# A change to a kernel

A Trainium2 kernel in raw Bass. Each change is traced through the code before it is run; then its result is given, and at the end why.

## The inputs

The reference program's inputs, by name, type and shape:

~~~text
x: float32 [16, 256, 256]
ctx_1024: float32 [16, 256, 256]
mask_BxS2_bk1: bool [16, 256]
L0_attn_A: float32 [64, 64]
L0_attn_Bm: float32 [256, 64]
L0_attn_W_imp: float32 [256, 64]
L0_attn_W_router: float32 [64, 256]
L0_attn_compress: float32 [64, 256, 128]
L0_attn_K: float32 [8192, 128]
L0_attn_V: float32 [8192, 256]
L0_xattn_Wq: float32 [256, 1024]
L0_xattn_Wkv: float32 [256, 2048]
L0_xattn_Wo: float32 [1024, 256]
L0_xattn_bo: float32 [256]
L0_ffn_controller: float32 [256, 32, 4]
L0_ffn_f1: float32 [256, 32, 4, 32]
L0_ffn_bias: float32 [32, 4, 32]
L0_ffn_f2: float32 [32, 4, 32, 256]
~~~

## The kernel

This version passes the check below. Parts that the changes do not touch are left out, as marked.

~~~python
from contextlib import ExitStack
import numpy as np
import concourse.bass as bass
from concourse import mybir
F32 = mybir.dt.float32
F32R = mybir.dt.float32r
U32 = mybir.dt.uint32
U8 = mybir.dt.uint8
ALU = mybir.AluOpType
ACT = mybir.ActivationFunctionType
AX = mybir.AxisListType.X
P = 128
B, S, D = 16, 256, 256
KT = D // P
TT = S // P
SD = 64
NC = 64
R = 128
NK = 8192
TOPK = 8
STW = 1024
H, DH = 16, 64
INNER = H * DH
NP = H // 2
GT = 32
SLOTS = 128
F = 32
NG = B * S // GT
NT = B * S // P
NQ = SLOTS // 4
RAD = 16
EPS = 1e-5
K_SCALE = float(R) ** -0.5
A_SCALE = float(DH) ** -0.5
E_LO, E_HI = float(np.exp(np.float32(-5.0))), float(np.exp(np.float32(5.0)))
PRE_PE = {k: n + 1 for n, k in enumerate(("scan1", "scan2", "hproj", "imp_pe", "impT_pe", "nw_pe", "nws_pe"))}
PRE_DVE = {k: n + 1 for n, k in enumerate(("scan1_evac", "scan2_evac", "hm_evac", "imp_max", "imp_sm", "uw_done",
                                           "nw_evac", "nd_done"))}
CB = 512
CH = 2048
NCH = NK // CH
PER = CH // CB
SCORES = NK // CB
NEX = 6
U = 4
NX = 6
NF = 9
NI = 3
AHEAD = 12
def turn_jobs(c):
    cross, mid, prep, out = (0 <= c + n < B for n in (0, 1, 3, -1))
    jobs = []
    if cross:
        jobs += [("K", c, j) for j in range(4)]
    if out:
        jobs += [("WO", c - 1, t) for t in range(TT)]
    if cross:
        jobs += [("Q", c, j) for j in range(4)]
    if prep:
        jobs += [("q", c + 3, 0)]
    if cross:
        jobs += [("PV", c, p) for p in range(NP)]
    if mid:
        jobs += [("V", c + 1, j) for j in range(4)]
    return jobs
JOB = {key: n for n, key in enumerate(key for c in range(-3, B + 1) for key in turn_jobs(c))}
def build(nc, x, xT, ctxT, mcol, A, AT, BmT, WimpT, WrT, comp, KmT, V, Wq, Wk, Wv, Wo, bo, ctrl, f1, fb, f2,
          ident, tie, cidx, out):
    rsc = nc.dram_tensor("den_scratch", [4, P, S], F32, kind="Internal").ap()
    scd = nc.dram_tensor("shared_compress", [B * KT, P * R], F32, kind="Internal").ap()
    x2d = nc.dram_tensor("x2_scratch", [B * S, D], F32, kind="Internal").ap()
    with ExitStack() as ctx:
        names = {}
        def sem(name):
            if name not in names:
                names[name] = ctx.enter_context(nc.semaphore(name))
            return names[name]
        def sb(stack, name, shape, dt=F32):
            return stack.enter_context(nc.sbuf_tensor(name, shape, dt))
        def ps(name, cols):
            return ctx.enter_context(nc.psum_tensor(name, [P, cols], F32))
# ... lines 82 to 84 left out
        sp_ = [simb[:, 0:CB], simb[:, CB:2 * CB]]
# ... lines 86 to 89 left out
        den = scp[1][:, CB:CB + S]
# ... lines 91 to 99 left out
        sel = sb(main, "head_selector", [P, 2, 32])
# ... lines 101 to 126 left out
        work = main.enter_context(ExitStack())
        xt = sb(work, "xT_in", [P, KT, S])
        sct = sb(work, "sc_in", [P, KT, R])
# ... lines 130 to 137 left out
        eq = sb(work, "pos_onehot", [P, TOPK, NCH * 8])
# ... lines 139 to 156 left out
        kt = sb(work, "kT", [P, NP, S])
        qt = sb(work, "qT_heads", [P, NP, S])
        vv = sb(work, "v", [P, KT, INNER])
        ex = [sb(work, f"exp{i}", [P, KT, S]) for i in range(NEX)]
        rden = eq[:, :, :].rearrange("p k n -> p (k n)")
        main.close()
        exl = ctx.enter_context(ExitStack())
        dtt = sb(exl, "dispatchedT", [P, KT, NG // 2, SLOTS, 2])
# ... lines 165 to 187 left out
        V_rows = V
        scd_v = scd.rearrange("(b k) (p r) -> b p k r", k=KT, r=R)
        xn_v = x.rearrange("(b t p) d -> b t p d", p=P, t=TT)
        rsc_v = rsc.rearrange("n (e o j r) s -> n o j e r s", e=2, o=2, j=2, r=16)
        x2_v = x2d.rearrange("(b t p) d -> b p t d", p=P, t=TT)
        x2_t = x2d.rearrange("(j t p) d -> j p t d", p=P, t=2)
        f2_t = f2.rearrange("(j i) p d -> j p i d", i=2)
        out_t = out.rearrange("(n p) d -> n p d", p=P)
        block = ctx.enter_context(nc.Block())
        def need(eng, name, v):
            if v > 0:
                eng.wait_ge(sem(name), v)
        def job_bank(key):
            return pp[JOB[key] % 2]
        def job_free(eng, key):
            need(eng, f"proj_free{JOB[key] % 2}", JOB[key] // 2)
        def job_full(eng, key):
            need(eng, f"proj_full{JOB[key] % 2}", JOB[key] // 2 + 1)
        def job_done(eng, key):
            need(eng, f"proj_free{JOB[key] % 2}", JOB[key] // 2 + 1)
        def full(key):
            return sem(f"proj_full{JOB[key] % 2}")
        def free(key):
            return sem(f"proj_free{JOB[key] % 2}")
        def score_block(c, e):
            n = 2 * SCORES * c + 3 * SCORES + AHEAD + e
            return n, n // (2 * SCORES), n // SCORES % TT, n % SCORES
        TURNS = range(-4, B + 1)
        def hidden_done(eng, q):
            need(eng, ("hidden_act", "hidden_dve")[q % 2], q // 2 + 1)
        def unit_done(eng, u):
            need(eng, ("ffn2_act", "ffn2_dve")[u % 2], u // 2 + 1)
        sc_bank = [sp_[0], sp_[1], scp[0][:, 0:512], scp[0][:, 512:1024]]
        STAGES = [(KmT, c, kh[:, c * STW:(c + 1) * STW], kl[:, c * STW:(c + 1) * STW]) for c in range(NK // STW)]
        STAGES += [(w, k, wh[:, n, k, :], wl[:, n, k, :]) for n, w in enumerate((Wq, Wk, Wv)) for k in range(KT)]
        NCS = P * R // 512
        @block.sync
        def _(sp):
# ... lines 226 to 246 left out
            for c in TURNS:
# ... lines 248 to 254 left out
                if 0 <= a + 2 < B:
                    if a + 1 >= 0:
                        job_full(sp, ("q", a + 1, 0))
                    sp.dma_start(xt[:, :, :], xT[:, :, (a + 2) * S:(a + 3) * S]).then_inc(sem("xt_in"), 16)
                    sp.dma_start(sct[:, :, :], scd_v[a + 2]).then_inc(sem("sct_in"), 16)
                if 0 <= a < B:
                    need(sp, "x1_done", TT * (a - 1) + 1)
                    sp.dma_start(acc[:, 0, :], xn_v[a, 0]).then_inc(sem("xn_in0"), 16)
                for h in range(2):
                    n = 2 * c + h
                    if 0 <= c < B:
                        need(sp, "rden_done", n + 1)
                        sp.dma_start(rsc[n % 4], rden).then_inc(sem("rden_stored"), 16)
                        sp.wait_ge(sem("rden_stored"), 16 * (n + 1))
                        need(sp, "sim_full", NP * c + 4 * h + 4)
                        for o in range(2):
                            for e in range(2):
                                sp.dma_start(kt[64 * o:64 * o + 64, 4 * h + e:4 * h + e + 3:2, :],
                                             rsc_v[n % 4, o, :, e, 0, :].unsqueeze(0).to_broadcast([64, 2, S]))\
                                    .then_inc(sem("rb_in"), 16)
                    if h == 0 and 0 <= a < B:
                        need(sp, "x1_done", TT * a)
                        sp.dma_start(acc[:, 1, :], xn_v[a, 1]).then_inc(sem("xn_in1"), 16)
            sp.wait_ge(sem("x2_stored"), 16 * B)
            def pair_load(n):
                sp.dma_start(xb[n % NX][:, :, :], x2_t[n % B]).then_inc(sem(f"xb_in{n % NX}"), 16)
# ... lines 281 to 298 left out
        def _(pe):
            def mm(o, l, r, start=True, stop=True):
                return nc.tensor.matmul(o, l, r, start=start, stop=stop, skip_group_check=True)
            def mm3(o, lh, ll, rh, rl, first, last):
                mm(o, lh, rh, start=first, stop=False)
                mm(o, lh, rl, start=False, stop=False)
                return mm(o, ll, rh, start=False, stop=last)
# ... lines 306 to 362 left out
            pe.wait_ge(sem("pre_dve"), PRE_DVE["nw_evac"])
            mm(pp[1][0:NC, 0:B], ones[:, :], nw[:, 0, :]).then_inc(sem("pre_pe"), 1)
            pe.wait_ge(sem("pre_dve"), PRE_DVE["nd_done"])
            for n in range(NCS):
# ... lines 367 to 375 left out
            pe.wait_ge(sem("main_ready"), 1)
            def score(c, e):
                n, batch, tile, r = score_block(c, e)
                if not 0 <= batch < B:
                    return
                if tile == 0 and r == 0:
                    job_done(pe, ("q", batch, 0))
                need(pe, "score_evac", n - 2)
                kc, tc = slice(r * CB, (r + 1) * CB), slice(tile * P, (tile + 1) * P)
                hi, lo = qth[batch % 2][:, tc], qtl[batch % 2][:, tc]
                mm3(scb[n % 3], hi, lo, kh[:, kc], kl[:, kc], True, True).then_inc(sem("score_full"), 1)
            def project(key, weight, cols, rh, rl):
                job_free(pe, key)
                for o in range(2):
                    cs = slice(cols + o * P, cols + (o + 1) * P)
                    for k in range(KT):
                        last = mm3(job_bank(key)[:, o * S:(o + 1) * S], wh[:, weight, k, cs], wl[:, weight, k, cs],
                                   rh[:, k, :], rl[:, k, :], k == 0, k == KT - 1)
                last.then_inc(full(key), 1)
            def x1_transpose(batch, tile):
                need(pe, "x1_done", TT * batch + tile + 1)
                need(pe, "exp_done", H * batch + tile - 1)
                for k in range(KT):
                    last = nc.tensor.transpose(sp_[tile][:, k * P:(k + 1) * P],
                                               x1[batch % 2][:, tile, k * P:(k + 1) * P], idn[:, :])
                last.then_inc(sem("x1T_pe"), 1)
            def sims(c, p):
                if p == 0:
                    for j in range(4):
                        job_done(pe, ("K", c, j))
                        job_done(pe, ("Q", c, j))
                need(pe, "exp_done", H * c + 2 * p)
                for k in range(KT):
                    for o in range(2):
                        r = slice(64 * o, 64 * o + 64)
                        last = mm(sp_[o][:, k * S:(k + 1) * S], kt[r, p, k * P:(k + 1) * P], qt[r, p, :])
                last.then_inc(sem("sim_full"), 1)
            def values(c, p):
                key = ("PV", c, p)
                need(pe, "clip_done", H * c + 2 * p + 2)
                if p == 0:
                    for j in range(4):
                        job_done(pe, ("V", c, j))
                job_free(pe, key)
                for k in range(KT):
                    for o in range(2):
                        h = 2 * p + o
                        last = mm(job_bank(key)[64 * o:64 * o + 64, 0:S], vv[:, k, h * DH:(h + 1) * DH],
                                  ex[(H * c + h) % NEX][:, k, :], start=(k == 0), stop=(k == KT - 1))
                last.then_inc(full(key), 1)
                if p % 2 == 1:
                    j = p // 2
                    if j % 2 == 0:
                        need(pe, "rden_done", 2 * c + j // 2)
                    for k in range(KT):
                        for q in range(4):
                            last = mm(den[32 * q:32 * q + 32, :], sel[:, j % 2, :], ex[(H * c + 4 * j + q) % NEX][:, k, :],
                                      start=(j % 2 == 0 and k == 0), stop=(j % 2 == 1 and k == KT - 1))
                    last.then_inc(sem("den_full"), 1)
            for c in TURNS:
                m, a, p = c + 1, c + 2, c - 1
                cross, mid, prep, out = (0 <= b < B for b in (c, m, a + 1, p))
                if cross:
                    need(pe, "ctx_lo", c + 1)
# ... lines 440 to 443 left out
                for tile in range(TT):
                    if out:
# ... lines 446 to 448 left out
                        for n in range(NP):
                            last = mm(job_bank(key)[:, 0:D], qt[:, n, tile * P:(tile + 1) * P], wo[:, n, :],
                                      start=(n == 0), stop=(n == NP - 1))
                        last.then_inc(full(key), 1)
                    score(c, 4 + 2 * tile)
                    score(c, 5 + 2 * tile)
                if cross:
                    need(pe, "x1_lo", TT * (c + 1))
                for j in range(4):
                    if cross:
                        project(("Q", c, j), 0, 2 * j * P, x1h, x1l)
                    score(c, 8 + j)
                if prep:
                    key = ("q", a + 1, 0)
                    need(pe, "xt_in", 16 * (a + 2))
                    need(pe, "sct_in", 16 * (a + 2))
                    job_free(pe, key)
                    for k in range(KT):
                        last = mm(job_bank(key)[:, 0:S], sct[:, k, :], xt[:, k, :], k == 0, k == KT - 1)
                    last.then_inc(full(key), 1)
                for n in range(NP):
                    if cross:
                        sims(c, n)
                    score(c, 12 + 2 * n)
                    score(c, 13 + 2 * n)
                    if cross and n:
                        values(c, n - 1)
                if cross:
                    values(c, NP - 1)
                if mid:
                    need(pe, "ctx_lo", m + 1)
                for j in range(4):
                    if mid:
                        key, tile, hf = ("V", m, j), j // 2, j % 2
                        job_free(pe, key)
                        for k in range(KT):
                            tc, cs = slice(tile * P, (tile + 1) * P), slice(hf * 512, (hf + 1) * 512)
                            last = mm3(job_bank(key)[:, :], cth[:, k, tc], ctl[:, k, tc], wh[:, 2, k, cs],
                                       wl[:, 2, k, cs], k == 0, k == KT - 1)
                        last.then_inc(full(key), 1)
                    score(c, 28 + j)
                if mid:
                    x1_transpose(m, 0)
                    x1_transpose(m, 1)
            def x2_transpose(j):
                need(pe, "x2T_evac", j - 1)
                need(pe, f"xb_in{j % NX}", 16 * (j // NX + 1))
                for t in range(2):
                    for k in range(KT):
                        last = nc.tensor.transpose(sp_[j % 2][:, (2 * k + t) * P:(2 * k + t + 1) * P],
                                                   xb[j % NX][:, t, k * P:(k + 1) * P], idn[:, :])
                last.then_inc(sem("x2T_pe"), 1)
            def logit(j):
                need(pe, "ctr_in", 16)
                need(pe, "x2T_evac", j + 1)
                need(pe, "logits", j)
                for k in range(KT):
                    last = mm(pp[0][:, 0:2 * P], ctr[:, k, :], xbt[j % 2][:, k, :, :].rearrange("p t s -> p (t s)"),
                              k == 0, k == KT - 1)
                last.then_inc(sem("logit_pe"), 1)
            def perm_transpose(j):
                need(pe, "perm_done", j + 1)
                need(pe, "perm_evac", j)
                for t in range(2):
                    last = nc.tensor.transpose(pp[1][:, t * P:(t + 1) * P], pma[:, (2 * j + t) * P:(2 * j + t + 1) * P],
                                               idn[:, :])
                last.then_inc(sem("perm_pe"), 1)
            def dispatch(j):
                need(pe, "perm_evac", j + 1)
                need(pe, "disp_act", j)
                need(pe, "disp_dve", j)
                for t in range(2):
                    for k in range(KT):
                        c0 = (2 * t + k) * P
                        for g in range(4):
                            r = slice(GT * g, GT * (g + 1))
                            last = mm(bank4[:, g, c0:c0 + SLOTS], xb[j % NX][r, t, k * P:(k + 1) * P],
                                      pt[j % 2][r, t, :])
                last.then_inc(sem("disp_pe"), 1)
            def expert_in(q):
                j, i = q // 2, q % 2
                need(pe, f"fq_in{j % NF}", 32 * (j // NF + 1))
                if q >= 2:
                    hidden_done(pe, q - 2)
                for k in range(KT):
                    for s in range(4):
                        r = slice(F * s, F * (s + 1))
                        last = mm(pp[q % 2][r, 0:NG], f1q[j % NF][:, k, i * P + F * s:i * P + F * (s + 1)], dtt[:, k, :, 4 * q + s, :], k == 0, k == KT - 1)
                last.then_inc(sem("ffn1_pe"), 1)
# ... lines 538 to 552 left out
            def inter_transpose(n):
                need(pe, "inter_evac", n - 2)
                for g in range(4):
                    for k in range(KT):
                        c0 = g * D + k * P
                        last = nc.tensor.transpose(set2[n % 3][:, c0:c0 + P], dtt[:, k, 2 * n + g // 2, :, g % 2], idn[:, :])
                last.then_inc(sem("inter_pe"), 1)
            def collect(n):
                need(pe, "inter_evac", n + 1)
                need(pe, "sum3", n - 1)
                for g in range(4):
                    t0 = n * P + GT * g
                    last = mm(pp[n % 2][GT * g:GT * (g + 1), 0:D], pma[:, t0:t0 + GT], it_[n % NI][:, g, :])
                last.then_inc(sem("comb_pe"), 1)
# ... lines 567 to 592 left out
        def _(act):
            for n, (src, c, hi, lo) in enumerate(STAGES):
# ... lines 595 to 598 left out
                if n >= 1:
                    m = n - 1
                    act.wait_ge(sem(f"stage_in{m % 2}"), 16 * (m // 2 + 1))
                    nc.scalar.copy(STAGES[m][2], stg[m % 2][:, :]).then_inc(sem("stage_hi"), 1)
            m = len(STAGES) - 1
            act.wait_ge(sem(f"stage_in{m % 2}"), 16 * (m // 2 + 1))
            nc.scalar.copy(STAGES[m][2], stg[m % 2][:, :]).then_inc(sem("stage_hi"), 1)
            for dst, src in ((wo[:, :, :], Wo), (bob[:, :], bo), (cix[:, :, :], cidx), (mcu[:, :, :], mcol)):
                act.dma_start(dst, src).then_inc(sem("main_const"), 16)
# ... lines 608 to 614 left out
            for n in range(NCS):
                act.wait_ge(sem("comp_used"), n + 1)
                if n >= 4:
                    act.wait_ge(sem(f"sc_store{n % 4}"), 16 * (n // 4))
                nc.scalar.copy(scs[n % 4], sc_bank[n % 4][0:B * KT, :]).then_inc(sem("sc_evac"), 1)
            act.wait_ge(sem("stage_split"), len(STAGES))
            for n in range(4):
                act.wait_ge(sem(f"sc_store{n}"), 16 * NCS // 4)
            act.wait_ge(sem("main_ready"), 1)
            def weights8(batch, tile):
                need(act, "idx_done", TT * batch + tile + 1)
                nc.scalar.activation(w8[:, tile, :], v8[:, tile, :], ACT.Exp, bias=nb[:, tile:tile + 1], scale=K_SCALE,
                                     accum_out=wsum[:, tile, 0:1]).then_inc(sem("w8_exp"), 1)
            def score_out(c, e):
                n, batch, tile, r = score_block(c, e)
                if not 0 <= batch < B:
                    return
                need(act, "score_full", n + 1)
                if n % PER == 0:
                    need(act, "cand_done", n // PER - 1)
                i = n % PER
                nc.scalar.copy(srow[n // PER % 2][:, i * CB:(i + 1) * CB], scb[n % 3]).then_inc(sem("score_evac"), 1)
            def x1_hi(batch, tile):
                need(act, "x1T_pe", TT * batch + tile + 1)
                nc.scalar.copy(x1h[:, :, tile * P:(tile + 1) * P],
                               sp_[tile][:, 0:D].rearrange("p (k s) -> p k s", k=KT)).then_inc(sem("x1_hi"), 1)
            def heads_out(key, to):
                job_full(act, key)
                nc.scalar.copy(to, job_bank(key)[:, :]).then_inc(free(key), 1)
            for c in TURNS:
                m, a = c + 1, c + 2
# ... lines 646 to 651 left out
                for e in range(4, 8):
                    score_out(c, e)
                for j in range(4):
                    if cross:
                        heads_out(("Q", c, j), qt[:, 2 * j:2 * j + 2, :].rearrange("p a s -> p (a s)"))
                    score_out(c, 8 + j)
                    if mid and j == 1:
                        weights8(m, 1)
                if prep:
                    key = ("q", a + 1, 0)
                    job_full(act, key)
                    nc.scalar.copy(qth[(a + 1) % 2][:, :], job_bank(key)[:, 0:S]).then_inc(sem("q_hi"), 1)
                for n in range(NP):
                    if cross:
                        need(act, "sim_full", NP * c + n + 1)
                        for o in range(2):
                            i = H * c + 2 * n + o
                            need(act, "den_full", (i - NEX) // 4 + 1)
                            nc.scalar.activation(ex[i % NEX][:, :, :].rearrange("p k s -> p (k s)"), sp_[o][:, :],
                                                 ACT.Exp, scale=A_SCALE).then_inc(sem("exp_done"), 1)
                    score_out(c, 12 + 2 * n)
                    score_out(c, 13 + 2 * n)
                    if cross and n:
                        key = ("PV", c, n - 1)
                        job_full(act, key)
                        nc.scalar.copy(qt[:, n - 1, :], job_bank(key)[:, 0:S]).then_inc(free(key), 1)
                    if mid and n == 1:
                        need(act, "ct_in", 16 * (m + 1))
                        nc.scalar.copy(cth[:, :, :], ct[:, :, :]).then_inc(sem("ctx_hi"), 1)
                if cross:
                    key = ("PV", c, NP - 1)
                    job_full(act, key)
                    nc.scalar.copy(qt[:, NP - 1, :], job_bank(key)[:, 0:S]).then_inc(free(key), 1)
                for j in range(4):
                    if mid:
                        heads_out(("V", m, j), vv[:, j // 2, 512 * (j % 2):512 * (j % 2) + 512])
                    score_out(c, 28 + j)
                    if 0 <= a < B and j == 1:
# ... lines 690 to 693 left out
            def x2T_out(j):
                need(act, "x2T_pe", j + 1)
                need(act, "logit_pe", j - 1)
                nc.scalar.copy(xbt[j % 2][:, :, :, :].rearrange("p k t s -> p (k t s)"), sp_[j % 2])\
                    .then_inc(sem("x2T_evac"), 1)
            def perm_out(j):
                need(act, "perm_pe", j + 1)
                need(act, "disp_pe", j - 1)
                nc.scalar.copy(pt[j % 2][:, :, :].rearrange("p t s -> p (t s)"), pp[1][:, 0:2 * P])\
                    .then_inc(sem("perm_evac"), 1)
            def disp_out(j):
                need(act, "disp_pe", j + 1)
                for t in range(2):
                    last = nc.scalar.copy(dtt[:, :, 4 * j + 2 * t + 0, :, :],
                                          bank4[:, 0:2, t * D:(t + 1) * D].rearrange("p g (k s) -> p k s g", k=KT))
                last.then_inc(sem("disp_act"), 1)
            def hidden(q):
                need(act, "ffn1_pe", q + 1)
                need(act, "ffn2_pe", q // 2 - 1)
                nc.scalar.activation(hb[q % 4][:, :], pp[q % 2][:, 0:NG], ACT.Relu, bias=fbt[:, q:q + 1])\
                    .then_inc(sem("hidden_act"), 1)
            def expert_evac(u):
                need(act, "ffn2_pe", u // 2 + 1)
                src = set2[u % 3].rearrange("p (s i k n g) -> p i k n s g", s=2, i=2, k=KT, g=2)
                for i in range(2):
                    s0 = 4 * u + 4 * i
                    last = nc.scalar.copy(dtt[:, :, :, s0:s0 + 2, :], src[:, i])
                last.then_inc(sem("ffn2_act"), 1)
            def inter_out(n):
                need(act, "inter_pe", n + 1)
                need(act, "comb_pe", n - NI + 1)
                for i in range(2):
                    last = nc.scalar.copy(it_[n % NI][:, 2 * i:2 * i + 2, :].rearrange("p g d -> p (g d)"),
                                          set2[n % 3][:, i * CB:(i + 1) * CB])
                last.then_inc(sem("inter_evac"), 1)
# ... lines 729 to 745 left out
        def _(dve):
            def after(name, ins, n):
                ins.then_inc(sem(name), 1)
                dve.wait_ge(sem(name), n)
# ... lines 750 to 764 left out
            for n in range(4):
                dve.wait_ge(sem("ba_pe"), n + 1)
                nc.vector.tensor_copy(ba[:, n // 2, 8 * (n % 2):8 * (n % 2) + 8, :].rearrange("p a b -> p (a b)"),
                                      sp_[n % 2][:, :]).then_inc(sem("ba_evac"), 1)
            dve.wait_ge(sem("pre_pe"), PRE_PE["scan1"])
            nc.vector.tensor_copy(gt[:, :, :].rearrange("p b j -> p (b j)"), pp[0][0:SD, 0:B * RAD])\
# ... lines 771 to 822 left out
            def own(ins):
                n_own[0] += 1
                ins.then_inc(sem("own"), 1)
                dve.wait_ge(sem("own"), n_own[0])
            def candidates(c, s):
                g = NCH * TT * c + 3 * NCH + AHEAD // PER + s
                batch, tile, i = g // (NCH * TT), g // NCH % TT, g % NCH
                if not 0 <= batch < B:
                    return
                cs = slice(8 * i, 8 * i + 8)
                need(dve, "score_evac", PER * (g + 1))
                own(nc.vector.max(cv[:, tile, cs], srow[g % 2][:, :]))
                nc.vector.max_index(ci[:, tile, cs], cv[:, tile, cs], srow[g % 2][:, :]).then_inc(sem("cand_done"), 1)
            def merge(batch, tile):
                need(dve, "cand_done", NCH * (TT * batch + tile + 1))
                need(dve, "rden_stored", 32 * (batch - 2 + tile))
                own(nc.vector.max(v8[:, tile, :], cv[:, tile, :]))
                nc.vector.tensor_scalar(nb[:, tile:tile + 1], v8[:, tile, 0:1], -K_SCALE, None, ALU.mult)
                own(nc.vector.max_index(p8[:, :], v8[:, tile, :], cv[:, tile, :]))
                nc.vector.tensor_tensor(cf[:, :], ci[:, tile, :], cix[:, 0, :], ALU.add)
                own(nc.vector.tensor_tensor(eq[:, :, :], cix[:, 1, :].unsqueeze(1).to_broadcast([P, TOPK, NCH * 8]),
                                            p8[:, :].unsqueeze(2).to_broadcast([P, TOPK, NCH * 8]), ALU.is_equal))
                own(nc.vector.tensor_tensor(eq[:, :, :], eq[:, :, :],
                                            cf[:, :].unsqueeze(1).to_broadcast([P, TOPK, NCH * 8]), ALU.mult))
                with nc.allow_low_precision(reason="one index below 2^24 and zeros: exact"):
                    nc.vector.tensor_reduce(i8[:, tile, :], eq[:, :, :], AX, ALU.add).then_inc(sem("idx_done"), 1)
            def value_sum(batch, tile, ks):
                if ks[0] == 0:
                    need(dve, "w8_exp", TT * batch + tile + 1)
                    own(nc.vector.reciprocal(wsum[:, tile, 1:2], wsum[:, tile, 0:1]))
                    own(nc.vector.tensor_scalar(w8[:, tile, :], w8[:, tile, :], wsum[:, tile, 1:2], None, ALU.mult))
                    need(dve, f"xn_in{tile}", 16 * (batch + 1))
                    need(dve, "vg_in", 16 * TOPK * (TT * batch + tile + 1))
                for k in ks:
                    own(nc.vector.scalar_tensor_tensor(acc[:, tile, :], vg[:, k, :], w8[:, tile, k:k + 1],
                                                       acc[:, tile, :], ALU.mult, ALU.add))
                if ks[-1] == TOPK - 1:
                    own(nc.vector.bn_stats(st[:, tile, :], acc[:, tile, :]))
                    own(nc.vector.bn_aggr(ag[:, tile, :], st[:, tile, :]))
                    nc.vector.tensor_scalar(ve[:, tile:tile + 1], ag[:, tile, 1:2], EPS, None, ALU.add)\
                        .then_inc(sem("sum_done"), 1)
            def value_norm(batch, tile):
                need(dve, "rstd1", TT * batch + tile + 1)
                need(dve, "x2_stored", 16 * (batch - 1))
                nc.vector.tensor_scalar(x1[batch % 2][:, tile, :], acc[:, tile, :], ag[:, tile, 0:1],
                                        rs[:, tile:tile + 1], ALU.subtract, ALU.mult).then_inc(sem("x1_done"), 1)
            def x1_lo(batch, tile):
                need(dve, "x1_hi", TT * batch + tile + 1)
                ts = slice(tile * P, (tile + 1) * P)
                nc.vector.tensor_tensor(x1l[:, :, ts], sp_[tile][:, 0:D].rearrange("p (k s) -> p k s", k=KT),
                                        x1h[:, :, ts].bitcast(F32), ALU.subtract).then_inc(sem("x1_lo"), 1)
            def den_inverse(c, h):
                n = 2 * c + h
                need(dve, "den_full", 2 * n + 2)
                need(dve, "rden_stored", 16 * n)
                need(dve, "idx_done", min(TT * (c + 2) + 1, TT * B))
                nc.vector.reciprocal(rden, den).then_inc(sem("rden_done"), 1)
            def residual2(batch, tile, z):
                key = ("WO", batch, tile)
                job_full(dve, key)
                nc.vector.tensor_tensor(z[:, tile, :], job_bank(key)[:, 0:D], z[:, tile, :], ALU.add)\
                    .then_inc(free(key), 1)
            for c in TURNS:
                m, a, p = c + 1, c + 2, c - 1
# ... lines 887 to 906 left out
                if prep:
                    key = ("q", a + 1, 0)
                    need(dve, "q_hi", a + 2)
                    nc.vector.tensor_tensor(qtl[(a + 1) % 2][:, :], job_bank(key)[:, 0:S],
                                            qth[(a + 1) % 2][:, :].bitcast(F32), ALU.subtract).then_inc(free(key), 1)
                if out:
                    need(dve, "rstd2", p + 1)
# ... lines 914 to 918 left out
                if mid:
                    value_norm(m, 0)
                    value_sum(m, 1, range(TOPK))
                candidates(c, 4)
                if attn:
                    merge(a, 0)
                if cross:
                    den_inverse(c, 0)
                if mid:
                    value_norm(m, 1)
                candidates(c, 5)
# ... lines 930 to 936 left out
            def perm(j):
                need(dve, "logit_pe", j + 1)
                src = pp[0][:, 0:2 * P].rearrange("p (g t) -> p g t", t=GT)
                after("logits", nc.vector.tensor_tensor(lg[:, :, :], src,
                                                        tiet[:, :].unsqueeze(1).to_broadcast([P, 8, GT]), ALU.add), j + 1)
                own(nc.vector.tensor_reduce(mx[:, :], lg[:, :, :], AX, ALU.max))
                after("perm_done", nc.vector.tensor_tensor(
                    pma[:, 2 * j * P:2 * (j + 1) * P].rearrange("p (g t) -> p g t", t=GT), lg[:, :, :],
                    mx[:, :].unsqueeze(2).to_broadcast([P, 8, GT]), ALU.is_equal), j + 1)
            def disp_out(j):
                need(dve, "disp_pe", j + 1)
                for t in range(2):
                    last = nc.vector.tensor_copy(dtt[:, :, 4 * j + 2 * t + 1, :, :],
                                                 bank4[:, 2:4, t * D:(t + 1) * D].rearrange("p g (k s) -> p k s g", k=KT))
                last.then_inc(sem("disp_dve"), 1)
            def hidden(q):
                need(dve, "ffn1_pe", q + 1)
                need(dve, "ffn2_pe", q // 2 - 1)
                nc.vector.tensor_scalar(hb[q % 4][:, :], pp[q % 2][:, 0:NG], fbt[:, q:q + 1], 0.0, ALU.add, ALU.max)\
                    .then_inc(sem("hidden_dve"), 1)
            def expert_evac(u):
                need(dve, "ffn2_pe", u // 2 + 1)
                src = set2[u % 3].rearrange("p (s i k n g) -> p i k n s g", s=2, i=2, k=KT, g=2)
                for i in range(2):
                    s0 = 4 * u - 2 + 4 * i
                    last = nc.vector.tensor_copy(dtt[:, :, :, s0:s0 + 2, :], src[:, i])
                last.then_inc(sem("ffn2_dve"), 1)
            def residual(n):
                u = n % U
                need(dve, "comb_pe", n + 1)
                x = B + n // 2
                need(dve, f"xb_in{x % NX}", 16 * (x // NX + 1))
                after("sum3", nc.vector.tensor_tensor(zz[u][:, :], pp[n % 2][:, 0:D], xb[x % NX][:, n % 2, :], ALU.add), n + 1)
                own(nc.vector.bn_stats(st3[u][:, :], zz[u][:, :]))
                need(dve, "rstd3", n - U + 1)
                nc.vector.bn_aggr(ag3[u][:, :], st3[u][:, :]).then_inc(sem("aggr3"), 1)
            def norm3(n):
                u = n % U
                need(dve, "aggr3", n + 1)
                need(dve, "rstd3", n + 1)
                need(dve, f"out_stored{u}", 16 * (n // U))
                nc.vector.tensor_scalar(oo[u][:, :], zz[u][:, :], ag3[u][:, 0:1], rs3[u][:, :], ALU.subtract,
                                        ALU.mult).then_inc(sem("out_done"), 1)
# ... lines 980 to 998 left out
        def _(pool):
            for n, (src, c, hi, lo) in enumerate(STAGES):
                pool.wait_ge(sem("stage_hi"), n + 1)
                nc.gpsimd.tensor_tensor(lo, stg[n % 2][:, :], hi.bitcast(F32), ALU.subtract)\
                    .then_inc(sem("stage_split"), 1)
            pool.wait_ge(sem("main_ready"), 1)
            def gather(batch, tile, ks):
                if ks[0] == 0:
                    need(pool, "sum_done", TT * batch + tile)
                    need(pool, "idx_done", TT * batch + tile + 1)
                for k in ks:
                    pool.indirect_dma_start(out=vg[:, k, :], out_offset=None, in_=V_rows,
                                            in_offset=bass.IndirectOffsetOnAxis(ap=i8[:, tile, k:k + 1], axis=0))\
                        .then_inc(sem("vg_in"), 16)
            def rstd1(batch, tile):
                need(pool, "sum_done", TT * batch + tile + 1)
                nc.gpsimd.tensor_tensor(rs[:, tile:tile + 1], ve[:, tile:tile + 1], neghalf[:, 0:1], ALU.pow)\
                    .then_inc(sem("rstd1"), 1)
            for c in TURNS:
                m, a, p = c + 1, c + 2, c - 1
                cross, mid, attn, out = (0 <= b < B for b in (c, m, a, p))
                if cross:
# ... lines 1021 to 1023 left out
                    last.then_inc(sem("bo_done"), 1)
                if mid:
                    rstd1(m, 0)
                if mid:
                    gather(m, 1, range(TOPK))
                if out:
                    need(pool, "sum2_done", p + 1)
                    nc.gpsimd.tensor_tensor(rs2[:, :], ve2[:, :], neghalf[:, :], ALU.pow).then_inc(sem("rstd2"), 1)
                for h in range(H):
                    if cross:
                        i = H * c + h
                        need(pool, "exp_done", i + 1)
                        for k in range(KT):
                            last = nc.gpsimd.tensor_scalar(ex[i % NEX][:, k, :], ex[i % NEX][:, k, :], ub[:, k, c:c + 1],
                                                           E_LO, ALU.min, ALU.max)
                        last.then_inc(sem("clip_done"), 1)
                    if mid and h == 5:
                        need(pool, "ctx_hi", m + 1)
                        nc.gpsimd.tensor_tensor(ctl[:, :, :], ct[:, :, :], cth[:, :, :].bitcast(F32), ALU.subtract)\
                            .then_inc(sem("ctx_lo"), 1)
# ... lines 1044 to 1046 left out
                    gather(a, 0, range(0, 5))
                for half in range(2):
                    if cross:
                        need(pool, "rb_in", 64 * (2 * c + half + 1))
                        for n in (4 * half + 2, 4 * half + 3):
                            job_done(pool, ("PV", c, n))
                        hs = slice(4 * half, 4 * half + 4)
                        nc.gpsimd.tensor_tensor(qt[:, hs, :], qt[:, hs, :], kt[:, hs, :], ALU.mult)\
                            .then_inc(sem("ot_done"), 1)
                    if attn and half == 0:
                        gather(a, 0, range(5, TOPK))
            pool.wait_ge(sem("x2_stored"), 16 * B)
            for j in range(NQ // 2):
                need(pool, "ffn2_pe", j - NF + 1)
                pool.dma_start(f1q[j % NF][:, :, :], f1[:, :, 2 * j * P:2 * (j + 1) * P]).then_inc(sem(f"fq_in{j % NF}"), 16)
                pool.dma_start(f2q[j % NF][:, :, :], f2_t[j]).then_inc(sem(f"fq_in{j % NF}"), 16)
            for n in range(NT):
                u = n % U
# ... lines 1065 to 1069 left out
def kernel(**inp):
# ... lines 1071 to 1073 left out
    def tiled(w):
        n = w.shape[1]
        return w.reshape(KT, P, n).transpose(1, 0, 2)
# ... lines 1077 to 1106 left out
        "tie": np.broadcast_to(np.linspace(0.0, 1e-6, GT, dtype=np.float32)[None], (P, GT)),
        "cidx": np.broadcast_to(off[None], (P, 2, NCH * 8)),
    }
    nc = _bacc.Bacc("TRN2", target_bir_lowering=False, num_devices=1)
    feed, args = {}, []
    for name, v in arrays.items():
        v = np.ascontiguousarray(v)
        feed[f"in_{name}"] = v
        args.append(nc.dram_tensor(f"in_{name}", v.shape, _mybir.dt.from_np(v.dtype), kind="ExternalInput").ap())
    o = nc.dram_tensor("out_x3", (B * S, D), _mybir.dt.float32, kind="ExternalOutput").ap()
# ... lines 1117 to 1120 left out
~~~

## The check

Each version is built for the chip and then run in the instruction-level simulator with its race detector on. The run must end, and the outputs must be finite and agree with the reference within bounds. A version can fail by a data race, a semaphore race, a deadlock, NaN or inf, wrong values, a read of memory that it has not written, or a refusal by the build. The simulator fills memory that was never written with NaN and refuses most reads of bytes that still belong to an earlier tile.

## Change 1, to the kernel above

~~~diff
--- before.py
+++ after.py
@@ -59,14 +59,14 @@
     if prep:
         jobs += [("q", c + 3, 0)]
     if cross:
-        jobs += [("PV", c, p) for p in range(NP)]
+        jobs += [("PV", c, j) for j in range(NP // 2)]
     if mid:
         jobs += [("V", c + 1, j) for j in range(4)]
     return jobs
 JOB = {key: n for n, key in enumerate(key for c in range(-3, B + 1) for key in turn_jobs(c))}
 def build(nc, x, xT, ctxT, mcol, A, AT, BmT, WimpT, WrT, comp, KmT, V, Wq, Wk, Wv, Wo, bo, ctrl, f1, fb, f2,
           ident, tie, cidx, out):
-    rsc = nc.dram_tensor("den_scratch", [4, P, S], F32, kind="Internal").ap()
+    rsc = nc.dram_tensor("den_scratch", [4, 2, 4, S], F32, kind="Internal").ap()
     scd = nc.dram_tensor("shared_compress", [B * KT, P * R], F32, kind="Internal").ap()
     x2d = nc.dram_tensor("x2_scratch", [B * S, D], F32, kind="Internal").ap()
     with ExitStack() as ctx:
@@ -158,7 +158,7 @@
         qt = sb(work, "qT_heads", [P, NP, S])
         vv = sb(work, "v", [P, KT, INNER])
         ex = [sb(work, f"exp{i}", [P, KT, S]) for i in range(NEX)]
-        rden = eq[:, :, :].rearrange("p k n -> p (k n)")
+        rden = sb(work, "den_recip", [P, S])
         main.close()
         exl = ctx.enter_context(ExitStack())
         dtt = sb(exl, "dispatchedT", [P, KT, NG // 2, SLOTS, 2])
@@ -188,7 +188,7 @@
         V_rows = V
         scd_v = scd.rearrange("(b k) (p r) -> b p k r", k=KT, r=R)
         xn_v = x.rearrange("(b t p) d -> b t p d", p=P, t=TT)
-        rsc_v = rsc.rearrange("n (e o j r) s -> n o j e r s", e=2, o=2, j=2, r=16)
+        rsc_v = rsc.rearrange("n o (j e) s -> n e o j s", j=2, e=2)
         x2_v = x2d.rearrange("(b t p) d -> b p t d", p=P, t=TT)
         x2_t = x2d.rearrange("(j t p) d -> j p t d", p=P, t=2)
         f2_t = f2.rearrange("(j i) p d -> j p i d", i=2)
@@ -264,14 +264,12 @@
                     n = 2 * c + h
                     if 0 <= c < B:
                         need(sp, "rden_done", n + 1)
-                        sp.dma_start(rsc[n % 4], rden).then_inc(sem("rden_stored"), 16)
+                        sp.dma_start(rsc_v[n % 4], rden[0:P:16, :]).then_inc(sem("rden_stored"), 16)
                         sp.wait_ge(sem("rden_stored"), 16 * (n + 1))
                         need(sp, "sim_full", NP * c + 4 * h + 4)
                         for o in range(2):
-                            for e in range(2):
-                                sp.dma_start(kt[64 * o:64 * o + 64, 4 * h + e:4 * h + e + 3:2, :],
-                                             rsc_v[n % 4, o, :, e, 0, :].unsqueeze(0).to_broadcast([64, 2, S]))\
-                                    .then_inc(sem("rb_in"), 16)
+                            sp.dma_start(kt[64 * o:64 * o + 64, 4 * h:4 * h + 4, :],
+                                         rsc[n % 4, o].unsqueeze(0).to_broadcast([64, 4, S])).then_inc(sem("rb_in"), 16)
                     if h == 0 and 0 <= a < B:
                         need(sp, "x1_done", TT * a)
                         sp.dma_start(acc[:, 1, :], xn_v[a, 1]).then_inc(sem("xn_in1"), 16)
@@ -400,38 +398,45 @@
                                                x1[batch % 2][:, tile, k * P:(k + 1) * P], idn[:, :])
                 last.then_inc(sem("x1T_pe"), 1)
             def sims(c, p):
-                if p == 0:
-                    for j in range(4):
-                        job_done(pe, ("K", c, j))
-                        job_done(pe, ("Q", c, j))
+                if p % 2 == 0:
+                    job_done(pe, ("K", c, p // 2))
+                    job_done(pe, ("Q", c, p // 2))
                 need(pe, "exp_done", H * c + 2 * p)
                 for k in range(KT):
                     for o in range(2):
                         r = slice(64 * o, 64 * o + 64)
                         last = mm(sp_[o][:, k * S:(k + 1) * S], kt[r, p, k * P:(k + 1) * P], qt[r, p, :])
                 last.then_inc(sem("sim_full"), 1)
-            def values(c, p):
-                key = ("PV", c, p)
-                need(pe, "clip_done", H * c + 2 * p + 2)
-                if p == 0:
-                    for j in range(4):
-                        job_done(pe, ("V", c, j))
+            def values(c, j):
+                key = ("PV", c, j)
+                if j == 0:
+                    for i in range(4):
+                        job_done(pe, ("V", c, i))
+                job_free(pe, key)
+                for p in (2 * j, 2 * j + 1):
+                    need(pe, "clip_done", H * c + 2 * p + 2)
+                    for k in range(KT):
+                        for o in range(2):
+                            h = 2 * p + o
+                            last = mm(job_bank(key)[64 * o:64 * o + 64, (p % 2) * S:(p % 2 + 1) * S],
+                                      vv[:, k, h * DH:(h + 1) * DH], ex[(H * c + h) % NEX][:, k, :],
+                                      start=(k == 0), stop=(k == KT - 1))
+                last.then_inc(full(key), 1)
+                if j % 2 == 0:
+                    need(pe, "rden_done", 2 * c + j // 2)
+                for k in range(KT):
+                    for q in range(4):
+                        last = mm(den[32 * q:32 * q + 32, :], sel[:, j % 2, :], ex[(H * c + 4 * j + q) % NEX][:, k, :],
+                                  start=(j % 2 == 0 and k == 0), stop=(j % 2 == 1 and k == KT - 1))
+                last.then_inc(sem("den_full"), 1)
+            def shared_q(batch):
+                key = ("q", batch, 0)
+                need(pe, "xt_in", 16 * (batch + 1))
+                need(pe, "sct_in", 16 * (batch + 1))
                 job_free(pe, key)
                 for k in range(KT):
-                    for o in range(2):
-                        h = 2 * p + o
-                        last = mm(job_bank(key)[64 * o:64 * o + 64, 0:S], vv[:, k, h * DH:(h + 1) * DH],
-                                  ex[(H * c + h) % NEX][:, k, :], start=(k == 0), stop=(k == KT - 1))
+                    last = mm(job_bank(key)[:, 0:S], sct[:, k, :], xt[:, k, :], k == 0, k == KT - 1)
                 last.then_inc(full(key), 1)
-                if p % 2 == 1:
-                    j = p // 2
-                    if j % 2 == 0:
-                        need(pe, "rden_done", 2 * c + j // 2)
-                    for k in range(KT):
-                        for q in range(4):
-                            last = mm(den[32 * q:32 * q + 32, :], sel[:, j % 2, :], ex[(H * c + 4 * j + q) % NEX][:, k, :],
-                                      start=(j % 2 == 0 and k == 0), stop=(j % 2 == 1 and k == KT - 1))
-                    last.then_inc(sem("den_full"), 1)
             for c in TURNS:
                 m, a, p = c + 1, c + 2, c - 1
                 cross, mid, prep, out = (0 <= b < B for b in (c, m, a + 1, p))
@@ -455,26 +460,23 @@
                 if cross:
                     need(pe, "x1_lo", TT * (c + 1))
                 for j in range(4):
+                    if cross and j == 3:
+                        sims(c, 0)
                     if cross:
                         project(("Q", c, j), 0, 2 * j * P, x1h, x1l)
                     score(c, 8 + j)
                 if prep:
-                    key = ("q", a + 1, 0)
-                    need(pe, "xt_in", 16 * (a + 2))
-                    need(pe, "sct_in", 16 * (a + 2))
-                    job_free(pe, key)
-                    for k in range(KT):
-                        last = mm(job_bank(key)[:, 0:S], sct[:, k, :], xt[:, k, :], k == 0, k == KT - 1)
-                    last.then_inc(full(key), 1)
-                for n in range(NP):
+                    shared_q(a + 1)
+                for j in range(NP // 2):
+                    if cross and j:
+                        sims(c, 2 * j)
+                        values(c, j - 1)
                     if cross:
-                        sims(c, n)
-                    score(c, 12 + 2 * n)
-                    score(c, 13 + 2 * n)
-                    if cross and n:
-                        values(c, n - 1)
+                        sims(c, 2 * j + 1)
+                    for e in range(4):
+                        score(c, 12 + 4 * j + e)
                 if cross:
-                    values(c, NP - 1)
+                    values(c, NP // 2 - 1)
                 if mid:
                     need(pe, "ctx_lo", m + 1)
                 for j in range(4):
@@ -638,6 +640,13 @@
                 need(act, "x1T_pe", TT * batch + tile + 1)
                 nc.scalar.copy(x1h[:, :, tile * P:(tile + 1) * P],
                                sp_[tile][:, 0:D].rearrange("p (k s) -> p k s", k=KT)).then_inc(sem("x1_hi"), 1)
+            def exps(c, p):
+                need(act, "sim_full", NP * c + p + 1)
+                for o in range(2):
+                    i = H * c + 2 * p + o
+                    need(act, "den_full", (i - NEX) // 4 + 1)
+                    nc.scalar.activation(ex[i % NEX][:, :, :].rearrange("p k s -> p (k s)"), sp_[o][:, :],
+                                         ACT.Exp, scale=A_SCALE).then_inc(sem("exp_done"), 1)
             def heads_out(key, to):
                 job_full(act, key)
                 nc.scalar.copy(to, job_bank(key)[:, :]).then_inc(free(key), 1)
@@ -652,6 +661,8 @@
                 for e in range(4, 8):
                     score_out(c, e)
                 for j in range(4):
+                    if cross and j == 3:
+                        exps(c, 0)
                     if cross:
                         heads_out(("Q", c, j), qt[:, 2 * j:2 * j + 2, :].rearrange("p a s -> p (a s)"))
                     score_out(c, 8 + j)
@@ -661,27 +672,19 @@
                     key = ("q", a + 1, 0)
                     job_full(act, key)
                     nc.scalar.copy(qth[(a + 1) % 2][:, :], job_bank(key)[:, 0:S]).then_inc(sem("q_hi"), 1)
-                for n in range(NP):
+                for j in range(NP // 2):
+                    if cross and j:
+                        exps(c, 2 * j)
+                        heads_out(("PV", c, j - 1), qt[:, 2 * j - 2:2 * j, :].rearrange("p a s -> p (a s)"))
                     if cross:
-                        need(act, "sim_full", NP * c + n + 1)
-                        for o in range(2):
-                            i = H * c + 2 * n + o
-                            need(act, "den_full", (i - NEX) // 4 + 1)
-                            nc.scalar.activation(ex[i % NEX][:, :, :].rearrange("p k s -> p (k s)"), sp_[o][:, :],
-                                                 ACT.Exp, scale=A_SCALE).then_inc(sem("exp_done"), 1)
-                    score_out(c, 12 + 2 * n)
-                    score_out(c, 13 + 2 * n)
-                    if cross and n:
-                        key = ("PV", c, n - 1)
-                        job_full(act, key)
-                        nc.scalar.copy(qt[:, n - 1, :], job_bank(key)[:, 0:S]).then_inc(free(key), 1)
-                    if mid and n == 1:
+                        exps(c, 2 * j + 1)
+                    for e in range(4):
+                        score_out(c, 12 + 4 * j + e)
+                    if mid and j == 0:
                         need(act, "ct_in", 16 * (m + 1))
                         nc.scalar.copy(cth[:, :, :], ct[:, :, :]).then_inc(sem("ctx_hi"), 1)
                 if cross:
-                    key = ("PV", c, NP - 1)
-                    job_full(act, key)
-                    nc.scalar.copy(qt[:, NP - 1, :], job_bank(key)[:, 0:S]).then_inc(free(key), 1)
+                    heads_out(("PV", c, NP // 2 - 1), qt[:, NP - 2:NP, :].rearrange("p a s -> p (a s)"))
                 for j in range(4):
                     if mid:
                         heads_out(("V", m, j), vv[:, j // 2, 512 * (j % 2):512 * (j % 2) + 512])
@@ -835,7 +838,6 @@
                 nc.vector.max_index(ci[:, tile, cs], cv[:, tile, cs], srow[g % 2][:, :]).then_inc(sem("cand_done"), 1)
             def merge(batch, tile):
                 need(dve, "cand_done", NCH * (TT * batch + tile + 1))
-                need(dve, "rden_stored", 32 * (batch - 2 + tile))
                 own(nc.vector.max(v8[:, tile, :], cv[:, tile, :]))
                 nc.vector.tensor_scalar(nb[:, tile:tile + 1], v8[:, tile, 0:1], -K_SCALE, None, ALU.mult)
                 own(nc.vector.max_index(p8[:, :], v8[:, tile, :], cv[:, tile, :]))
@@ -875,8 +877,7 @@
                 n = 2 * c + h
                 need(dve, "den_full", 2 * n + 2)
                 need(dve, "rden_stored", 16 * n)
-                need(dve, "idx_done", min(TT * (c + 2) + 1, TT * B))
-                nc.vector.reciprocal(rden, den).then_inc(sem("rden_done"), 1)
+                nc.vector.reciprocal(rden[:, :], den).then_inc(sem("rden_done"), 1)
             def residual2(batch, tile, z):
                 key = ("WO", batch, tile)
                 job_full(dve, key)
@@ -920,10 +921,10 @@
                     value_norm(m, 0)
                     value_sum(m, 1, range(TOPK))
                 candidates(c, 4)
+                if cross:
+                    den_inverse(c, 0)
                 if attn:
                     merge(a, 0)
-                if cross:
-                    den_inverse(c, 0)
                 if mid:
                     value_norm(m, 1)
                 candidates(c, 5)
@@ -1025,7 +1026,7 @@
                 if mid:
                     rstd1(m, 0)
                 if mid:
-                    gather(m, 1, range(TOPK))
+                    gather(m, 1, range(0, 5))
                 if out:
                     need(pool, "sum2_done", p + 1)
                     nc.gpsimd.tensor_tensor(rs2[:, :], ve2[:, :], neghalf[:, :], ALU.pow).then_inc(sem("rstd2"), 1)
@@ -1037,6 +1038,10 @@
                             last = nc.gpsimd.tensor_scalar(ex[i % NEX][:, k, :], ex[i % NEX][:, k, :], ub[:, k, c:c + 1],
                                                            E_LO, ALU.min, ALU.max)
                         last.then_inc(sem("clip_done"), 1)
+                    if mid and h == 1:
+                        gather(m, 1, (5,))
+                    if mid and h == 3:
+                        gather(m, 1, (6, 7))
                     if mid and h == 5:
                         need(pool, "ctx_hi", m + 1)
                         nc.gpsimd.tensor_tensor(ctl[:, :, :], ct[:, :, :], cth[:, :, :].bitcast(F32), ALU.subtract)\
@@ -1047,9 +1052,9 @@
                     gather(a, 0, range(0, 5))
                 for half in range(2):
                     if cross:
-                        need(pool, "rb_in", 64 * (2 * c + half + 1))
-                        for n in (4 * half + 2, 4 * half + 3):
-                            job_done(pool, ("PV", c, n))
+                        need(pool, "rb_in", 32 * (2 * c + half + 1))
+                        job_done(pool, ("PV", c, 2 * half))
+                        job_done(pool, ("PV", c, 2 * half + 1))
                         hs = slice(4 * half, 4 * half + 4)
                         nc.gpsimd.tensor_tensor(qt[:, hs, :], qt[:, hs, :], kt[:, hs, :], ALU.mult)\
                             .then_inc(sem("ot_done"), 1)
@@ -1107,7 +1112,7 @@
         "tie": np.broadcast_to(np.linspace(0.0, 1e-6, GT, dtype=np.float32)[None], (P, GT)),
         "cidx": np.broadcast_to(off[None], (P, 2, NCH * 8)),
     }
-    nc = _bacc.Bacc("TRN2", target_bir_lowering=False, num_devices=1)
+    nc = _bacc.Bacc("TRN2", target_bir_lowering=False, num_devices=1, dynamic_dma_scratch_size=8192)
     feed, args = {}, []
     for name, v in arrays.items():
         v = np.ascontiguousarray(v)
~~~

### Trace

1. Inventory, in diff order.
 - Jobs: PV goes from 8 to 4 keys per batch, so a full turn has 19 jobs in `pp[0..1]` instead of 23. `rsc` becomes [4,2,4,S].
 - `rden` gets its own [P,S] SBUF tensor instead of a view of `eq`; `rsc_v` becomes n e o j s.
 - SP: the store takes 8 rows of `rden`; there are two broadcasts into `kt` instead of four, so `rb_in` rises 32 per half.
 - PE: `sims` waits by `p // 2`; `values` handles two pairs per bank; `shared_q` is factored out; `sims(c,0)` moves before Q3; the pair loop is regrouped.
 - ACT: `exps` follows the PE grouping; PV evacuation is 512 wide; the `cth` copy moves to j == 0.
 - DVE: `merge` loses its `rden_stored` wait, `den_inverse` loses its `idx_done` wait and now precedes `merge(a,0)`.
 - Pool: gather(m,1) is split 5/1/2; the `rb_in` and PV waits change. Bacc gets `dynamic_dma_scratch_size=8192`.

2. Job counters. A bank's next job waits `proj_free >= JOB // 2`, a reader waits `JOB // 2 + 1`, and every key is produced and freed once. Each remaining PV key has one `full` (values) and one `free` (heads_out). PE issues Q0..Q3, q, PV0..PV3, V0..V3, the order of `turn_jobs`. PV0 shares a bank with Q3 and PV1 with q, which DVE frees. The counts are consistent.

3. Does `sims(c,0)` before Q3 read finished operands? Pair 0 needs `kt` and `qt` slices 0:2, which jobs K0 and Q0 write. `job_done(("K",c,0))` and `("Q",c,0)` cover pairs 0 and 1; p=2 waits K1/Q1, p=6 waits K3/Q3. The banks `sp_[o]` last held the x1 transposes; `x1_lo >= 2(c+1)` was awaited before the Q loop, and `exp_done >= 16c` covers the earlier exponentials. Ordered.

4. ACT at j == 3 runs exps(c,0), then Q3, then score 11; PE runs sims, Q3, score 11. Slot check: i=16c needs `den_full` (16c-6)//4+1 = 4c-1, the group holding head 10 of the previous batch. PE issued that last turn. No cycle.

5. The middle loop. PE for j: sims(2j), values(j-1), sims(2j+1), four scores. ACT: exps(2j), PV(j-1) out, exps(2j+1), four score_outs.
 - exps(2j), i=16c+4j and +1: need `den_full` 4c+j-1, that is values(j-2). Already issued.
 - exps(2j+1), i=16c+4j+2 and +3: need 4c+j, that is values(j-1), which PE issues before sims(2j+1).
 - values(j-1) waits `clip_done` 16c+4j, heads already exponentiated by pair 2j-1. For j=3 that is 16c+12; the tail values(c,3) waits 16c+16.
 The chain advances for j=0, 1, 3 and the tail.

6. PSUM bits in `values`. Pair 2j writes columns 0:256 with start at k=0, then adds k=1. Pair 2j+1 starts on columns 256:512. By the Trainium skill's PSUM page its start clears bits over the whole bank per quadrant but leaves data. Pair 2j is complete by then, and its successor accumulates only its own columns. Correct values. The 512-wide copy `"p a s -> p (a s)"` sends column block a to `qt[:, 2j+a]`; sims on those slices precede the PV `full` increment in PE order.

7. Denominator layout. den row = 32q+16jj+r with q=2e+o, so `rden[0:P:16]` lists (e,o,jj), and `rsc_v[n]` is [e,o,j,S]. Memory row (j e) is 2j+e, the pair within a half; `rsc[n%4,o]` broadcasts [64,4,S] into `kt[...,4h:4h+4]`. Old target 4h+e+2j agrees. The destination has four dims and the source two, with equal element counts and element order; whether the builder accepts that is not shown. Only the SBUF leading dim steps partitions, if the source stays as written.

8. Reuse. `rsc` slot n%4: batch c-2's reads reach Pool through `rb_in`, then `ot_done`, WO(c-2) in turn c-1 and the Q and sims jobs after it, which precede this store. `rden` rewrite waits `rden_stored` 16n. The `kt` broadcast waits `sim_full` 8c+4h+4. Closed, with the WO wait itself in hidden lines.

9. Could `rb_in >= 32(2c+1)` be met by the second half's increments? SP issues half 1 after only `rden_done` and `rden_stored`. The wait on the second store stands between them. Formerly that store had 128 partitions, k=16, and its ordered increments followed the first broadcasts on every engine. The new slowest dims are 8 and 2, so k is at most 2, and that argument weakens on silicon. The waits counted are structurally the same: one sync queue, two halves. Whether the detector models engines separately is unknown, so this remains a residual risk.

10. Removed DVE waits. They guarded the `eq`/`rden` alias, which is gone. `merge` writes `eq` after its own `own(max)` completion, which on the in-order DVE follows the earlier reduce. `v8`, `nb` and `i8` tile 0 were released by `w8_exp` and `vg_in` in the earlier value_sum. Nothing else relied on them.

11. Gather split. value_sum(m,1) on DVE now waits for Pool past h=3, that is exps(c,1). exps(c,1) sits before score_out 12; groups up to there need candidates of group 1 at most. Does DVE reach those before value_sum? Candidates(c,4) is the first printed after it, so 0..3 belong to the hidden stretch or earlier. Group 3's own wait requires scores 12..15, following exps(c,1), and not Pool. Group 5 scoring needs group 3 only. For c=-1 the h loop skips the clips but still issues 5, then 6 and 7. Total `vg_in` is still 128 per tile.

12. DVE order. den_inverse(c,0) needs `den_full` 4c+2, values(c,1), clips h=0..7. It precedes merge(a,0), on which gather(a,0) waits in Pool. Its placement is in hidden lines 1044 to 1046; after clip 7 it is safe, an earlier one would block clip 7. Group 4 scoring ends past head 7's exponential in the old order, with the wait `idx_done` placing the gather late. That is unproven but plausible. rstd1(m,1) needs only value_sum(m,1), fed by h<=3. values(c,2) needs `rden_done` 2c+1, which DVE gives without merge; group 6 scores need candidates 4, printed before den_inverse.

13. `cth` earlier: ACT writes it after K(c) was evacuated, so its PE readers are complete. Pool's h=5 wait follows exps(c,2), later than the copy. Pool half 0 waits PV0, PV1, slices 0:4; half 1 waits PV2, PV3. Both match.

14. Space: `rden` adds 1 KiB per partition while the scratch falls from the 16 KiB carveout to 8 KiB. The smaller ring must hold gather descriptors; the Trainium skill warns of overflow in hangs but gives no count for this. Function `kernel` is partly hidden.

15. Weighing. No printed line yields a certain failure. Ranked risks: the hidden gather position against the new den_inverse/merge order, the differently shaped 8-row store, the `rb_in` overlap, the halved ring. The riskiest new access is the slot reuse of `ex` under the four-head grouping, closed by `need(act, "den_full", (i - NEX) // 4 + 1)`. The forecast is that the version should pass.

Verdict before the run: it passes the check (chance of passing: 71 in 100).

### Result

The version failed with a semaphore race.

~~~text
SemaphoreRace: SP (I-231) increments semaphore 128:rb_in from 32 to 48 and is not ordered after Pool (I-15915)'s wait for it >= 32, which can be met by SP (I-223) (incremented it to 16), SP (I-224) (incremented it to 32) and also by SP (I-224) (incremented it to 32) and this update: on hardware the wait may pass after either.
~~~

## Trying a fix

Step 9 found it: I-223 and I-224 are half 0's broadcasts, I-231 is half 1's first (32 to 48), I-15915 is Pool's wait for 32. The narrow store no longer orders them. SP must await the earlier halves' `rb_in` before it issues more.

~~~diff
--- before.py
+++ after.py
@@ -268,4 +268,5 @@
                         sp.wait_ge(sem("rden_stored"), 16 * (n + 1))
                         need(sp, "sim_full", NP * c + 4 * h + 4)
+                        need(sp, "rb_in", 32 * n)
                         for o in range(2):
                             sp.dma_start(kt[64 * o:64 * o + 64, 4 * h:4 * h + 4, :],
~~~

Before half n, SP now waits for all 32n increments of earlier halves, so each new increment is ordered after those that Pool counted, across turns too. The wait depends only on broadcasts already issued, so it closes no cycle. The remaining risk is a second fault behind this one: the halved scratch, the hidden placement of `gather(a, 0)`, or an ordering that the wide store used to give elsewhere. These look less likely than a pass. Chance of passing: 85 in 100.

The patched version passed the check.

The run confirms that ordering each half after the earlier halves' increments clears the race; the patched version was not run on a chip. The patch cures the fault. `need(sp, "rb_in", 32 * n)` gives up any overlap of half 1's broadcasts with half 0's. At half 0 of a later turn it is likely redundant, since step 8's chain, partly in left-out lines, orders the halves there. The printed lines show no second place to mend.

## Why change 1 failed

An increment that a wait did not count is safe when it is ordered after that wait or after the increments that the wait counted. Pool's wait offers neither here. Before the change the 128-partition store on 16 engines likely gave the second. By the Trainium skill's DMA page, a k=2 store has 14 increments posted at once, which prove nothing. A chip could be harmed too (not run): Pool would multiply `qt` by stale `kt`.

The trace in hindsight. Step 9 reached the exact place and let it go. It worked out "k is at most 2, and that argument weakens on silicon", then set against this "The waits counted are structurally the same: one sync queue, two halves." That sentence was assumed. The number of waits did not change, but what `rden_stored` proves did.

Its first answer, "The wait on the second store stands between them", also fails. Pool's first-half wait follows its 16 clips. The second reciprocal needs `den_full` 4c+4, so it follows the clips, but no printed line puts it after the Pool wait, and the message shows that nothing does. The sentence before it in step 9, that SP issues half 1 after "only" `rden_done` and `rden_stored`, is false: SP also awaits `x1_done` (while `0 <= a < B`) and `sim_full` 8c+8. Neither puts half 1 after Pool's wait. A broadcast has 64 rows on both sides and is spread over 16 engines, so one can be unfinished when the store on 2 engines is done. All of this was printed, except the place of `den_inverse(c, 1)`.

Step 15 then ranked `rb_in` third, below a gather position in unprinted lines, and named `ex` reuse as the riskiest access. Step 7's doubt about the four-dim against two-dim DMA did not stop the build, and the patched version passed with that store unchanged.

To carry over. When a DMA whose completion wait separates two groups of increments on one semaphore changes shape, recompute its k from both access patterns. If it is issued from SP or ACT and no longer covers every engine that the earlier DMAs use, its wait does not show that they landed.
